# A change to a kernel

A Trainium2 kernel in raw Bass. Each change is traced through the code before it is run; then its result is given, and at the end why.

## The inputs

From the reference program:

~~~python
kernel_name = 'mk_conv_attn_hybrid_d2_conv_nhwc256_r4_683bda'
~~~

The reference program's inputs, by name, type and shape:

~~~text
x: float32 [16, 16, 16, 64]
L0_conv_Wi: float32 [64, 64]
L0_conv_bi: float32 [64]
L0_conv_Wl: float32 [64, 64]
L0_conv_bl: float32 [64]
L0_conv_Wg: float32 [64, 64]
L0_conv_bg: float32 [64]
L0_conv_Wo: float32 [64, 64]
L0_conv_bo: float32 [64]
L0_conv_gamma: float32 [64]
L0_conv_beta: float32 [64]
L1_attn_w_qkv: float32 [64, 192]
L1_attn_b_qkv: float32 [192]
L1_attn_w_proj: float32 [64, 64]
L1_attn_b_proj: float32 [64]
L1_ffn_W_gat: float32 [64, 16]
L1_ffn_att_src: float32 [4, 4]
L1_ffn_att_dst: float32 [4, 4]
L1_ffn_b_gat: float32 [16]
L1_ffn_ln_gamma: float32 [16]
L1_ffn_ln_beta: float32 [16]
L1_ffn_W1: float32 [4, 64, 128]
L1_ffn_b1: float32 [4, 128]
L1_ffn_W2: float32 [4, 128, 64]
L1_ffn_b2: float32 [4, 64]
L1_ffn_edge_index: int32 [2, 262144]
~~~

## The kernel

This version passes the check below. Parts that the changes do not touch are left out, as marked.

~~~python
from contextlib import ExitStack
import numpy as np
import concourse.bass as bass
from concourse import mybir
F32 = mybir.dt.float32
BF16 = mybir.dt.bfloat16
I32 = mybir.dt.int32
U16 = mybir.dt.uint16
ALU = mybir.AluOpType
ACT = mybir.ActivationFunctionType
AX = mybir.AxisListType
P = 128
B, HH, WW, C = 16, 16, 16, 64
U = 2
NP_ = HH * WW // U
T = B * HH * WW
COLS = T // U
CH = 512
NCH = COLS // CH
HEADS, D = 16, 4
# ... lines 21 to 25 left out
E_N = 262144
EXP = 4
FF = 128
GF = 16
PER = T // P
BUCKET = PER * T
EC = E_N // P
SEG, SEG_R = 128, 3
CAP = 184
SEG2_R = 5
L1N, L3N = EC // SEG * SEG_R * 8, 8 * SEG2_R * 8
USUAL = 160
# ... lines 38 to 43 stand in the diff
MCOLS = 4 + GF + 4 + 1
def shape_constants():
    def bf16_bits(x):
        return (np.ascontiguousarray(x, np.float32).view(np.uint32) >> 16).astype(np.uint16)
    r = np.arange(P)
    ident = np.eye(P, dtype=np.float32)
    pair = ((r[:, None] % C) // 2 == (r[None, :] % C) // 2).astype(np.float32) / (2 * HH * WW)
    mean = (r[:, None] // C == r[None, :] // C).astype(np.float32) / C
    ones3 = ((r % 32 >= 24) & (r % 32 < 27)).astype(np.float32)[:, None]
    f = np.float32
    upper = np.tile((r + 1) * f(BUCKET), (P, 1)).astype(f)
    lower = np.tile(r * f(BUCKET), (P, 1)).astype(f)
    cols = np.stack([r * BUCKET, r * PER, r % PER], 1).astype(f)
    cf = np.concatenate([ident, pair, mean, ones3, upper, lower, cols, np.tile(np.arange(PER), (P, 1)).astype(f)], 1)
    blocks = []
    for terms in (TERMS, TERMS_K):
        for g2 in range(2):
            m = np.zeros((P, P), np.float32)
            for j in range(4):
                for blk, term in enumerate(terms):
                    for d in range(D):
                        m[32 * term + 16 * g2 + D * j + d, 32 * j + blk * D + d] = 1
# ... lines 66 to 72 stand in the diff
    with ctx:
        def sb(name, shape, dt=F32):
            return ctx.enter_context(nc.sbuf_tensor(name, shape, dt))
        def sem(name):
            return ctx.enter_context(nc.semaphore(name))
        psum = ctx.enter_context(nc.psum_tensor("psum", [P, 8, CH], F32))
        ps = psum[:]
        lo = psum[:, 0:4, :].rearrange("p b c -> p (b c)")
        hi = psum[:, 4:8, :].rearrange("p b c -> p (b c)")
        cF = sb("cF", [P, 5 * P + 4 + PER])
        upper, lower = cF[:, 3 * P + 1:4 * P + 1], cF[:, 4 * P + 1:5 * P + 1]
        my_lower, my_first, my_j = (cF[:, 5 * P + 1 + n:5 * P + 2 + n] for n in range(3))
        jrow = cF[:, 5 * P + 4:5 * P + 4 + PER]
# ... lines 86 to 90 left out
        def part2(off, n, dt=F32):
            t = arena2[:, off:off + n]
            return t if dt == F32 else t.bitcast(dt)
# ... lines 94 to 98 left out
        wqkv = sb("wqkv", [P, 3 * C])
# ... lines 100 to 103 left out
        bv = sb("bv", [P, C])
        xtok = arena3[:, 0, :].rearrange("p (b c) -> p b c", b=B)
        xa = arena3[:, 1, :]
        work = sb("work", [P, 10, COLS])
        bufs = [work[:, n, :] for n in range(10)]
# ... lines 109 to 133 left out
        w2 = sb("w2", [P, EXP, C])
        b1c = sb("b1c", [P, EXP])
        b2b = sb("b2b", [P, EXP, C])
        ed = part2(0, 2048, I32)
        es = part2(2048, 2048, I32)
        key0, hl, ktmp = part2(4096, EC), part2(6144, EC, BF16).rearrange("p (s c) -> p s c", s=2), part2(8192, EC)
        high, low = part2(12800, EC, I32), arena3[:, 2, :].bitcast(I32)
        esf_ = part2(2048, EC)
# ... lines 142 to 144 left out
        cand = work[:, 7, 0:1024].rearrange("p (s q) -> p s q", s=8)
        kept2 = work[:, 7, 1024:1024 + L3N]
        upto = work[:, 8, 0:8 * CAP].rearrange("p (n b l) -> p n b l", n=4, b=2)
        excess = work[:, 8, 8 * CAP:8 * CAP + P]
        kept2_last = kept2.rearrange("p (n e) -> p n e", e=40)[:, :, 39]
        hl2 = part2(14880, EC, BF16).rearrange("p (s c) -> p s c", s=2)
        tail = work[:, 9, COLS - 1536:COLS]
        keys = work[:, 6, 0:CAP]
        dl = work[:, 6, CAP:2 * CAP]
        idx = sb("idx", [P, CAP], I32)
        idt = work[:, 5, 0:CAP].bitcast(I32)
        endf = wqkv[:, 0:CAP]
        endt = cF[0:LT, 3 * P + 1:5 * P + 1].rearrange("p (t b) -> p t b", t=2)
        over = sb("over", [P, 9])
        onehot = work[0:LT, 3:7, :].rearrange("p n (b j) -> p (n b) j", j=PER)
        onehott_all = work[:, 1:3, :].rearrange("p n c -> p (n c)")
        onehott = onehott_all[:, 0:PER * CAP // 2].bitcast(BF16).rearrange("p (b l) -> p b l", l=CAP)
        exs = work[0:LT, 0, :]
        dlb = work[:, 6, 2 * CAP:2 * CAP + CAP // 2].bitcast(BF16)
        gath = work[:, 7:10, :].rearrange("p n c -> p (n c)")[:, 0:CAP * NF].rearrange("p (l f) -> p l f", f=NF)
        ft = part2(0, 6144)[0:LT, :].rearrange("p (t f b) -> p t f b", t=2, f=NF)
        wm = part2(6144, 6400)[0:LT, :].rearrange("p (t b f) -> p t b f", t=2, f=MCOLS)
# ... lines 167 to 171 left out
        elog = part2(12544, 1024)[0:LT, :].rearrange("p (t h b) -> p t h b", t=2, h=4)
        emax = part2(13568, 1024)[0:LT, :].rearrange("p (t h b) -> p t h b", t=2, h=4)
# ... lines 174 to 177 left out
        ncl, pen4, srow = part2(17056, PER), part2(17088, PER), part2(17120, NF)
        st_den = sb("st_den", [P, PER, 4])
        hbt = ft_hbt = part2(13312, 768).rearrange("p (b u f) -> p b u f", b=B, u=U)
        oh = part2(0, (HB + LB) * HC, BF16).rearrange("p (n j c) -> p n j c", n=2, j=HB + LB)
# ... lines 182 to 187 stand in the diff
        fold = part2(12288, LB)
        dcr = part2(9728, 256).rearrange("p (b f) -> p b f", f=8)
        yb = arena3[:].rearrange("p n c -> p (n c)").rearrange("p (t e c) -> p t e c", t=B * U, e=EXP)
        fin = work[:, 0, :].rearrange("p (t c) -> p t c", c=C)
        gates = part2(1792, 128).rearrange("p (b e) -> p b e", e=EXP)
        gtok = part2(1920, 128).rearrange("p (b f) -> p b f", f=U * EXP)
# ... lines 194 to 196 left out
        hld = nc.dram_tensor("digits", [P, 2 * EC], BF16).ap()
        featd = nc.dram_tensor("node_columns", [NF, T], F32).ap()
        sumd = nc.dram_tensor("general_sums", [T, 4 + GF], F32).ap()
        GC = 8
        iota = part2(0, T)
        edi, esi = part2(T, EC, I32), part2(T + EC, EC, I32)
        edf, esf = part2(T + 2 * EC, EC), part2(T + 3 * EC, EC)
# ... lines 204 to 206 left out
        ohs = work[:, 0:8, :].rearrange("p n c -> p (n c)").bitcast(BF16).rearrange("p (c s) -> p c s", c=GC)
        pairs, absent, score, feat, prod = (work[:, 2 * n:2 * n + 2, :].rearrange("p n c -> p (n c)") for n in range(5))
        columns = work[0:NF, 0:2, :].rearrange("p n c -> p (n c)")
# ... lines 210 to 233 left out
        (ed_loaded, tab_stored, td_loaded, jp_loaded, dl_stored, dlb_loaded, fw_loaded) = (sem(n) for n in (
             "edges_loaded", "rows_stored", "td_loaded", "jp_loaded", "dl_stored", "dlb_loaded", "ffn_loaded"))
        weighed = sem("experts_weighed_by_vector")
        gates_turned, gtok_ready, scaled = (sem(n) for n in ("gates_in_token_rows", "token_gates_copied", "experts_scaled_by_scalar"))
        fold_ready, folded = sem("fold_ready"), sem("counts_folded")
        (slots_ready, slots_turned, over_ready, over_max, idx_ready, dl_turned, dl_used, hb_ready, hb_done, h_ready, h_used,
         cnt_done, f1_ready, hid_done, f2_ready, y_done) = (sem(n) for n in (
# ... lines 241 to 246 stand in the diff
             "merge_exp", "gates_done", "x2t_ready", "final_done", "onehot_done"))
        final_chain = sem("final_chain")
        own_sorted, upto_ready, upto_used = (sem(n) for n in ("own_sorted", "upto_ready", "upto_used"))
        ft_first = sem("first_half_copied")
# ... lines 251 to 257 stand in the diff
        tns_ready, exs_done = sem("chunk_staged"), sem("node_scores_copied")
        gathered = (sem("first_half_gathered"), sem("second_half_gathered"))
        pool_went_on = sem("pool_went_on")
        gch = sem("graph_chain")
        wext_done = sem("wext_done")
        class Steps:
            def __init__(self, eng, sem):
                self.eng, self.sem, self.n, self.base = eng, sem, 0, 0
            def step(self, ins):
                self.n += 1
                ins.then_inc(self.sem, 1)
            def wait(self):
                self.eng.wait_ge(self.sem, self.base + self.n)
            def link(self, ins):
                self.step(ins)
                self.wait()
# ... lines 274 to 291 left out
        def later(i, first):
            return not isinstance(i, int) or i > first
        def cs(c):
            return slice(c * CH, (c + 1) * CH)
        gt = gtok.rearrange("p b (u e) -> p (b u) e", e=EXP)
        block = ctx.enter_context(nc.Block())
        def by_node(rows, q):
            return rows[1024 * q:1024 * q + 1024, :].rearrange("(p j) f -> j p f", j=PER)
        @block.sync
        def _(sp):
# ... lines 302 to 306 left out
            for n, w in enumerate(("L0_conv_Wi", "L0_conv_Wg", "L0_conv_Wl", "L0_conv_Wo", "L1_attn_w_proj")):
                for u in range(U):
                    sp.dma_start(wbd[C * u:C * u + C, n, C * u:C * u + C], a[w]).then_inc(s_w, 16)
            for u in range(U):
                sp.dma_start(wqkv[C * u:C * u + C, :], a["L1_attn_w_qkv"]).then_inc(s_w, 16)
            sp.dma_start(cB.bitcast(U16), cb).then_inc(s_cb, 16)
            sp.wait_ge(hl_ready, 1)
            sp.dma_start(hld, hl.rearrange("p s c -> p (s c)")).then_inc(hl_stored, 16)
            sp.wait_ge(s_wo, NCH)
            for u in range(U):
                sp.dma_start(wext[C * u:C * u + C, 0:GF], a["L1_ffn_W_gat"]).then_inc(fw_loaded, 16)
                sp.dma_start(w1[C * u:C * u + C, :, :], a["L1_ffn_W1"].rearrange("e c f -> c e f")).then_inc(fw_loaded, 16)
            sp.dma_start(w2[:], a["L1_ffn_W2"].rearrange("e f c -> f e c")).then_inc(fw_loaded, 16)
            for e in range(EXP):
                sp.dma_start(b1c[:, e:e + 1], a["L1_ffn_b1"][e].rearrange("(f k) -> f k", k=1)).then_inc(fw_loaded, 16)
            for c in range(NCH):
                sp.wait_ge(s_tt, c + 1)
                cols = slice(2 * c * CH, 2 * (c + 1) * CH)
                for t in range(3):
                    for s_ in range(4):
                        sp.dma_start(stack[32 * t:32 * t + 32, s_, cols], flat_terms[32 * s_:32 * s_ + 32, t, cols]).then_inc(stacked[min(c, 1)], 16)
            sp.wait_ge(o_done, B)
            sp.dma_start(hl2.rearrange("p s c -> p (s c)"), hld).then_inc(hl_loaded, 16)
            sp.dma_start(part2(8192, 2048, U16), jpat).then_inc(jp_loaded, 16)
# ... lines 331 to 335 left out
            sp.dma_start(srow[:], tab[T - 1:T, :].broadcast_to([P, NF])).then_inc(td_loaded, 16)
            sp.wait_ge(idx_ready, 1)
            sp.dma_start(dld, dlb).then_inc(dl_stored, 16)
            sp.wait_ge(ln_out, 2 * NCH)
            sp.wait_ge(dl_stored, 16)
            for q in range(4):
                sp.dma_start(onehott[32 * q:32 * q + 32, :, :].rearrange("p b l -> p (b l)"),
                             dld[32 * q:32 * q + 32, :].rearrange("(a p) l -> a (p l)", a=1).broadcast_to([PER, PER * CAP])).then_inc(dlb_loaded, 16)
# ... lines 344 to 349 left out
        def _(pool):
            def largest():
                pool.wait_ge(over_ready, 1)
                pool.partition_all_reduce(over[:, 7:9], over[:, 5:7], P, bass.bass_isa.ReduceOp.max).then_inc(over_max, 1)
            gp = Steps(pool, pool_steps)
            def edge_keys():
                pool.wait_ge(ed_loaded, 32)
                gp.step(pool.tensor_scalar(ktmp, es, float(T - 1), float(4 * T * T), ALU.is_ge, ALU.mult))
                gp.link(pool.tensor_scalar(key0, ed, float(T), 1.0, ALU.mult, ALU.add))
                gp.step(pool.tensor_copy(esf_, es))
                gp.link(pool.tensor_tensor(key0, key0, ktmp, ALU.add))
                gp.link(pool.tensor_tensor(key0, key0, esf_, ALU.add))
                gp.link(pool.tensor_scalar(ktmp, key0, float(T * T), 1.0, ALU.is_lt, ALU.mult))
                pool.tensor_tensor(key0, key0, ktmp, ALU.mult).then_inc(keys_ready, 1)
                pool.wait_ge(keys_ready, 1)
# ... lines 365 to 372 stand in the diff
            pool.dma_start(bqk[:, :], a["L1_attn_b_qkv"][0:2 * C].rearrange("(c k) -> c k", k=1)).then_inc(s_rows, 16)
            pool.dma_start(bv[:, :], a["L1_attn_b_qkv"][2 * C:3 * C].rearrange("(k c) -> k c", k=1).broadcast_to([P, C])).then_inc(s_rows, 16)
            for n, w in enumerate(("L1_ffn_att_src", "L1_ffn_att_dst")):
                pool.dma_start(attb[:, n, :], a[w].rearrange("(a h) e -> a (h e)", a=1).broadcast_to([P, GF])).then_inc(s_rows, 16)
            for n, w in enumerate(("L1_ffn_b_gat", "L1_ffn_ln_gamma", "L1_ffn_ln_beta")):
                pool.dma_start(b16[:, n, :], a[w].rearrange("(a h) -> a h", a=1).broadcast_to([P, GF])).then_inc(s_rows, 16)
            pool.dma_start(b2b[:].rearrange("p e c -> p (e c)"), a["L1_ffn_b2"].rearrange("(a e) c -> a (e c)", a=1).broadcast_to([P, EXP * C])).then_inc(s_rows, 16)
# ... lines 380 to 387 left out
            def body(i, buf, one, two, three):
# ... lines 389 to 392 left out
                pool.tensor_copy(vstage[:, buf, :, :, 0:VW], v1[:, bass.ds(i * U, U), :, :]).then_inc(staged, 1)
            def keys_upto(pair):
# ... lines 395 to 398 left out
                for n in range(2):
                    gp.step(pool.tensor_scalar(upto[:, pair % 4, n, :], own, upper[:, 2 * pair + n:2 * pair + n + 1], None, ALU.is_le))
                gp.wait()
                pool.tensor_tensor(upto[:, pair % 4, :, :], upto[:, pair % 4, :, :],
                                   own.rearrange("p (n l) -> p n l", n=1).broadcast_to([P, 2, CAP]), ALU.mult).then_inc(upto_ready, 1)
# ... lines 404 to 412 left out
                pool.wait_ge(stacked[n], STACKED[n])
            pool.memset(rest, 0.0).then_inc(rest_zeroed, 1)
            pool.wait_ge(rest_zeroed, 1)
# ... lines 416 to 421 stand in the diff
            pool.wait_ge(idx_ready, 1)
            pool.wait_ge(tab_stored, 16)
            gather(0, LT, gathered[0])
            gather(LT, USUAL, gathered[1])
            with pool.If(longer > 0):
                gather(USUAL, CAP, rest_gathered)
# ... lines 428 to 438 stand in the diff
                pool.dma_start(esi, a["L1_ffn_edge_index"][0].rearrange("(p c) -> p c", p=P)).then_inc(ge_loaded, 16)
                pool.wait_ge(gcol_copied, 2)
                pool.dma_start(featd, columns).then_inc(gcol_stored, 16)
                pool.wait_ge(gcol_stored, 16)
                with pool.Fori(0, T // P, 1) as t:
                    pool_wait((gcounted, t + 1))
                    pool.dma_start(grow, tab[bass.ds(t * P, P), :]).then_inc(grow_loaded, 16)
                    for h in range(4):
                        pool_wait((ghead_done, t * 4 + h + 1))
                        pool.dma_start(score, featd[GF + h:GF + h + 1, :].broadcast_to([P, T])).then_inc(gscore_loaded, 16)
                        for e in range(4):
                            pool_wait((gfeat_done, t * GF + 4 * h + e + 1))
                            pool.dma_start(feat, featd[4 * h + e:4 * h + e + 1, :].broadcast_to([P, T])).then_inc(gfeat_loaded, 16)
                    pool_wait((gsum_ready, t + 1))
                    pool.dma_start(sumd[bass.ds(t * P, P), :], gsum).then_inc(gsum_stored, 16)
# ... lines 454 to 458 left out
        def _(pe):
# ... lines 460 to 469 left out
            for w in range(3):
                if w == 2:
                    pe.wait_ge(s_act, NCH)
                for c in range(NCH):
                    pe.matmul(ps[:, 4 * (w % 2) + c, :], wbd[:, w, :], xn[:, c * CH:(c + 1) * CH],
# ... lines 475 to 607 left out
            for c in range(NCH):
                pe.wait_ge(ln_out, NCH + c + 1)
                for b in range(4 * c, 4 * c + 4):
                    for u in range(U):
                        mm = pe.matmul(ps[:, u, b * NF:(b + 1) * NF], tn[C * u:C * u + C, b * P:(b + 1) * P],
                                       wext[C * u:C * u + C, :], start=True, stop=True)
            mm.then_inc(hb_ready, 1)
            pe.wait_ge(idx_ready, 1)
            for n, src in enumerate((dl, endf)):
                for t in range(2):
                    mm = pe.transpose(ps[0:LT, 6, (2 * n + t) * P:(2 * n + t + 1) * P], src[:, t * LT:(t + 1) * LT], ident)
            mm.then_inc(dl_turned, 1)
            pe.wait_ge(fw_loaded, 16 * 9)
            def up(i, e):
                n = 8 * i + 2 * e
                if e == 0:
# ... lines 624 to 629 stand in the diff
                    pe.matmul(ps[:, 4 * (e % 2) + u, :], w1[C * u:C * u + C, e, :], tns[C * u:C * u + C, :],
                              start=True, stop=True).then_inc(f1_ready, 1)
            def down(i, m):
                e, u, n = m // 2, m % 2, 8 * i + m
# ... lines 634 to 642 stand in the diff
                for c in range(HC):
                    r = slice(LB * (c % 4), LB * (c % 4) + LB)
                    mm = pe.matmul(ps[r, 7, 0:HB], oh[:, buf, HB:HB + LB, c], oh[:, buf, 0:HB, c],
                                   start=first and c < 4, stop=last and c >= HC - 4)
                mm.then_inc(h_used, 1)
            def chunk(i, first, last):
                up(i, 0)
                for m in range(8):
# ... lines 651 to 653 left out
                    count(i * 16 + 2 * m, 0, first and m == 0, False)
# ... lines 655 to 662 left out
            def turn(t):
                pe.wait_ge(gathered[t], 16 * (LT, USUAL - LT)[t])
                if t:
                    pe.wait_ge(lists_gathered, 1)
                for f in range(NF - 4):
                    mm = pe.transpose(ps[0:LT, f // 4, (f % 4) * P:(f % 4 + 1) * P], gath[:, t * LT:(t + 1) * LT, f], ident)
                mm.then_inc(ft_ready, 1)
            pe.wait_ge(y_done, 8 * NCH)
# ... lines 671 to 674 left out
            for t in range(2):
                for p in range(32):
                    for part in range(3):
                        mm = pe.matmul(ps[:, (t * 32 + p) // 16, p % 16 * 32:(p % 16 + 1) * 32],
                                       ot_all[:, p * CAP + t * LT:p * CAP + t * LT + P],
# ... lines 680 to 684 left out
            for t in range(2):
                for h in range(4):
                    mm = pe.transpose(ps[0:LT, 5 + t, h * P:(h + 1) * P], mseg[:, h, t * LT:(t + 1) * LT], ident)
# ... lines 688 to 731 left out
        def _(act):
            for n, w in enumerate(("L0_conv_bi", "L0_conv_bg", "L0_conv_bl", "L0_conv_gamma", "L0_conv_beta", "L0_conv_bo", "L1_attn_b_proj")):
                for u in range(U):
                    act.dma_start(bcol[C * u:C * u + C, n:n + 1], a[w].rearrange("(c k) -> c k", k=1)).then_inc(s_b, 16)
# ... lines 736 to 741 left out
            for c in range(NCH):
                act.wait_ge(s_z, c + 1)
                act.activation(inp[:, c * CH:(c + 1) * CH], ps[:, c, :], ACT.Silu, bias=bcol[:, BI:BI + 1]).then_inc(s_act, 1)
            for c in range(NCH):
                act.wait_ge(s_z, NCH + c + 1)
                act.activation(gate[:, c * CH:(c + 1) * CH], ps[:, 4 + c, :], ACT.Silu, bias=bcol[:, BG:BG + 1]).then_inc(s_act, 1)
            la_v = la[:].rearrange("p (n a) -> p a n", a=B)
            lb_v = lb[:].rearrange("p (a c h) -> p a h c", a=B, c=8)
            for c in range(NCH):
                act.wait_ge(s_z, 2 * NCH + c + 1)
                src = ps[:, c, :]
                act.activation(sq[:, c * CH:(c + 1) * CH], src, ACT.Sigmoid, scale=-1.0, bias=bcol[:, NBL:NBL + 1]).then_inc(s_act, 1)
# ... lines 754 to 772 left out
            act.wait_ge(s_rows, 16 * 8)
            for c in range(NCH):
                for u in range(U):
                    act.wait_ge(s_qk, 2 * c + u + 1)
                    act.activation(qkf[:, u, c * CH:(c + 1) * CH], ps[:, 4 * u + c, :], ACT.Identity, bias=bqk[:, 0:1]).then_inc(s_qkf, 1)
            def take(i, buf, s):
                act.wait_ge(ex_ready, i * 4 + s + 1)
                dst = qke[:, buf, s // 2, 2 * (s % 2):2 * (s % 2) + 2, :].rearrange("p g q -> p (g q)")
                if s < 2:
                    act.copy(dst, ps[:, 7, :]).then_inc(qke_ready, 1)
                else:
                    act.activation(dst, ps[:, 7, :], ACT.Identity, bias=ones3).then_inc(qke_ready, 1)
            def body(i, buf, one, two, three):
                for m in range(8):
                    if two:
# ... lines 788 to 791 left out
                        if m == 4:
# ... lines 793 to 795 left out
                            act.copy(ots[:, 0:2, :].rearrange("p g q -> p (g q)"), ps[:, 6, :]).then_inc(oe_done, 1)
                    if three and m % 2:
                        take(i + 1, (buf + 1) % 3, m // 2)
                if two:
                    act.wait_ge(pv_done, (i - 1) * 8 + 8)
                    act.copy(ots[:, 2:4, :].rearrange("p g q -> p (g q)"), ps[:, 6, :]).then_inc(oe_done, 1)
# ... lines 802 to 804 left out
            for c in (1, 3):
                act.wait_ge(s_ot, c + 1)
                act.copy(xc[:, cs(c)], ps[:, c, :]).then_inc(s_ote[1], 1)
            layernorm(2)
            act.wait_ge(hb_ready, 1)
            for u in range(U):
                act.copy(hbt[:, :, u, :], ps[:, u, 0:B * NF].rearrange("p (b f) -> p b f", b=B)).then_inc(hb_done, 1)
            act.wait_ge(fw_loaded, 16 * 9)
            def hidden(i, m):
                n = 8 * i + m
                if m == 0:
                    if later(i, 0):
                        act.wait_ge(f1_ready, n)
                    act.copy(tns, tn[:, bass.ds(i * CH, CH)]).then_inc(tns_ready, 1)
                act.wait_ge(f1_ready, n + 1)
                if m >= 4 or later(i, 0):
                    act.wait_ge(f2_ready, n - 3)
                act.activation(hid[:, m % 4, :], ps[:, 4 * (m // 2 % 2) + m % 2, :], ACT.Gelu, bias=b1c[:, m // 2:m // 2 + 1]).then_inc(hid_done, 1)
            ybv = yb.rearrange("p (b u) e c -> p b u e c", u=U)
            def expert_out(i, m):
                act.wait_ge(f2_ready, 8 * i + m + 1)
                act.copy(ybv[:, bass.ds(i * 4, 4), m % 2, m // 2, :], ps[:, 2 + m % 2, 0:4 * C].rearrange("p (t c) -> p t c", c=C)).then_inc(y_done, 1)
            def experts(i):
                for m in range(8):
                    hidden(i, m)
# ... lines 830 to 835 stand in the diff
                for k in range(2):
                    act.wait_ge(mg_in, n * 2 + k + 1)
                    act.activation(dtmp[k], dtmp[k], ACT.Exp).then_inc(mg_out, 1)
            act.wait_ge(ft_ready, 1)
            act.wait_ge(cnt_done, 1)
            act.copy(ft[:, 0, 0:GF + 4, :].rearrange("p f b -> p (f b)"), ps[0:LT, 0:5, :].rearrange("p b c -> p (b c)")).then_inc(ft_first, 1)
            exps(0)
            act.wait_ge(ft_ready, 2)
            act.copy(ft[:, 1, 12:20, :].rearrange("p f b -> p (f b)"), ps[0:LT, 3:5, :].rearrange("p b c -> p (b c)")).then_inc(ft_done, 1)
            for half in range(2):
                bs = slice(64 * half, 64 * half + 64)
                for t in range(2):
                    act.wait_ge(lg_done, 2 * half + t + 1)
                    act.activation(wm[:, t, bs, 0:4].rearrange("p b h -> p h b"), elog[:, t, :, bs], ACT.Exp).then_inc(lg_exp, 1)
# ... lines 850 to 856 left out
            st = [part2(1024 + 32 * n, 32) for n in range(6)]
            sc = part2(1280, 128).rearrange("p (b e) -> p b e", e=4)
            act.wait_ge(mg_in, 4)
# ... lines 860 to 866 stand in the diff
                    for e in (2, 3):
                        ins = act.mul(yb[:, t, e, :], yb[:, t, e, :], gt[:, t, e:e + 1])
                ins.then_inc(scaled, 1)
        @block.vector
        def _(v):
            def link(ins):
                chain[0] += 1
                ins.then_inc(dch, 1)
                v.wait_ge(dch, chain[0])
# ... lines 876 to 882 left out
            def rounds(first, last, n, outs, ins_):
                for r in range(first, last):
# ... lines 885 to 891 left out
            def sort_runs(first, last):
                rounds(0, SEG_R, SEG_R, [kept[:, 24 * n:24 * n + 24] for n in range(first, last)],
                       [key0[:, SEG * n:SEG * n + SEG] for n in range(first, last)])
            def sort_own(first, last):
                rounds(first, last, CAP // 8, [own], [kept])
# ... lines 897 to 900 left out
            v.tensor_tensor(xc[:].rearrange("p (b n) -> p b n", b=B), xa[:].rearrange("p (b n) -> p b n", b=B),
                            ps[:, 4, 0:B].rearrange("p (b k) -> p b k", k=1).broadcast_to([P, B, NP_]), ALU.subtract).then_inc(s_gc, 1)
# ... lines 903 to 908 left out
            v.tensor_tensor(xn[:].rearrange("p (b n) -> p b n", b=B), xc[:].rearrange("p (b n) -> p b n", b=B),
                            s16[:, 0, :].rearrange("p (b k) -> p b k", k=1).broadcast_to([P, B, NP_]), ALU.mult).then_inc(s_xn, 1)
# ... lines 911 to 913 left out
            v.tensor_single_scalar(high, ed, 5, ALU.logical_shift_right).then_inc(digits_split, 1)
            v.tensor_single_scalar(low, ed, LB - 1, ALU.bitwise_and).then_inc(digits_split, 1)
# ... lines 916 to 938 left out
            for b in range(B):
                ins = v.tensor_tensor(nat4(inp, b), xc[:].rearrange("p (h c a) -> p a h c", a=B, c=8)[:, b, :, :], per4(sq, b), ALU.add)
                if b % 4 == 3:
                    ins.then_inc(ln_in, 1)
                else:
                    chain[0] += 1
                    ins.then_inc(dch, 1)
            v.wait_ge(dch, chain[0])
            v.wait_ge(ln_in, NCH)
            def layernorm(k, out, last, aside=lambda: None):
                src = (inp, x1, x1)[k]
                for c in range(NCH):
                    v.wait_ge(ln_mean, k * NCH + c + 1)
                    v.tensor_tensor(xc[:, cs(c)], src[:, cs(c)], ps[:, c, :], ALU.subtract).then_inc(ln_cent, 1)
# ... lines 953 to 970 left out
            layernorm(1, tn, lambda c, ins: ins.then_inc(ln_out, 1), last_runs)
            sort_own(0, 4)
            for c in range(NCH):
                v.wait_ge(s_qkf, 2 * c + 2)
                full, left = (x[:, :, cs(c)].rearrange("p u (b n) -> p u b n", b=4) for x in (qkf, qkr))
# ... lines 976 to 979 left out
                v.tensor_tensor(t3, left, t2, ALU.subtract).then_inc(s_tt, 1)
            v.wait_ge(s_v, 1)
            v.wait_ge(s_rows, 16 * 8)
            v1v = v1[:].rearrange("p (b u) h v -> p b u h v", u=U)
            for u in range(U):
                for k in range(2):
                    for b in range(8):
                        ins = v.tensor_tensor(v1v[:, 8 * k + b, u, :, 0:D],
                                              ps[:, 4 * u + k, b * C:(b + 1) * C].rearrange("p (h d) -> p h d", d=D),
                                              bv[:].rearrange("p (h d) -> p h d", d=D), ALU.add)
                        if (u, k, b) != (1, 1, 7):
                            chain[0] += 1
                            ins.then_inc(dch, 1)
            v.wait_ge(dch, chain[0])
            ins.then_inc(s_v1, 1)
# ... lines 995 to 1013 left out
            def sort_bucket(first, last):
                rounds(first, last, CAP // 8, [keys], [kept2])
            def fold_scores():
                v.wait_ge(fw_loaded, 16 * 9)
                v.wait_ge(s_rows, 16 * 8)
                for n in range(2):
                    g.link(v.tensor_tensor(attt[:, n, :], wext[:, 0:GF], attb[:, n, :], ALU.mult))
                    ins = v.reduce_sum(wext[:, GF + 4 * n:GF + 4 * n + 4], attt[:, n, :].rearrange("p (h e) -> p h e", h=4), AX.X)
                    if n:
                        ins.then_inc(wext_done, 1)
                    else:
                        g.step(ins)
            def aside(i, m):
# ... lines 1027 to 1032 left out
                        if m == 5:
                            v.memset(gone[:, 3:4], 0.0).then_inc(own_sorted, 1)
                elif i < B - 3:
                    if slot_pair(i, m) is not None:
# ... lines 1037 to 1042 stand in the diff
                    n = 8 * (i - (B - 3)) + m
                    if n < 4 * SEG2_R:
                        sort_sixteens(n % 4, n // 4)
                    else:
                        sort_bucket(n - 4 * SEG2_R, n - 4 * SEG2_R + 1)
            def finish_lists():
# ... lines 1049 to 1059 left out
                g.link(v.tensor_scalar(dl[:], idt, my_first, None, ALU.subtract))
                g.link(v.tensor_scalar(endf[:], keys[:], 0.0, -1000.0, ALU.is_equal, ALU.mult))
                g.link(v.tensor_tensor(dl[:], dl[:], endf[:], ALU.add))
                g.step(v.tensor_copy(dlb, dl))
# ... lines 1064 to 1077 stand in the diff
                    for h in range(HEADS):
                        v.wait_ge(s1_ready, i * 16 + h + 1)
                        v.reduce_max(mx[:, h, :], ps[:, h % 2, :].rearrange("p (u k) -> p u k", u=U), AX.X).then_inc(mx_done, 1)
                        if h % 2 and h < HEADS - 1:
# ... lines 1082 to 1092 left out
                    for qt in range(U):
                        v.tensor_tensor(val(1, qt), val(0, qt), part(0, qt), ALU.subtract).then_inc(mxc, 1)
# ... lines 1095 to 1098 left out
                    v.tensor_tensor(part(2, 0), val(1, 0), part(1, 0), ALU.subtract).then_inc(mxc, 1)
                    v.tensor_tensor(part(2, 1), val(1, 1), part(1, 1), ALU.subtract).then_inc(mxc, 1)
# ... lines 1101 to 1104 left out
                    for b in range(2):
                        v.tensor_tensor(q2[:, 2 * b:2 * b + 2, :].rearrange("p g q -> p (g q)"), ps[:, b, :],
                                        qke[:, buf, 0, 2 * b:2 * b + 2, :].rearrange("p g q -> p (g q)"), ALU.add).then_inc(q2_ready, 1)
                    aside(i, 7)
                if two:
# ... lines 1110 to 1113 left out
                    for qt in range(U):
                        v.wait_ge(rd_done, j_ * 3 + 2 + qt)
                        ins = v.tensor_tensor(o[:, bass.ds(j_, 1), qt, :].rearrange("p a (h d) -> p (a h) d", d=D), pvv[qt][:, :, 0:D],
                                              rden[:, qt, :].rearrange("p (h k) -> p h k", k=1).broadcast_to([P, HEADS, D]), ALU.mult)
                        ins.then_inc((rd_done, o_done)[qt], 1)
# ... lines 1119 to 1129 left out
                v.scalar_tensor_tensor(x1[:, cs(c)], ps[:, c, :], bcol[:, BP:BP + 1], x1[:, cs(c)], ALU.add, ALU.add).then_inc(ln_in, 1)
            layernorm(2, tn, lambda c, ins: ins.then_inc(ln_out, 1), lambda: sort_bucket(14, 18))
            sort_bucket(18, CAP // 8)
            finish_lists()
# ... lines 1134 to 1155 stand in the diff
            heads4 = lambda t: t.rearrange("p b (h k) -> p b h k", k=1).broadcast_to([P, PER, 4, 4])
            def old_maxima():
                g.link(v.tensor_tensor(dtmp[3], st_m[:], d4, ALU.add))
                leaky(dtmp[4], dtmp[3])
            def rescale(m_new):
                g.link(v.tensor_tensor(dtmp[3], m_new, d4, ALU.add))
                leaky(dtmp[5], dtmp[3])
                v.tensor_tensor(dtmp[0], dtmp[4], dtmp[5], ALU.subtract).then_inc(mg_in, 1)
            def merge_row(n, row, counts):
                g.link(v.tensor_scalar(pen4[:], counts, 0.0, -BIG, ALU.is_le, ALU.mult))
                g.link(v.tensor_tensor(dtmp[6], row[:, GF:GF + 4].rearrange("p (b h) -> p b h", b=1).broadcast_to([P, PER, 4]),
                                       pen4[:].rearrange("p (b h) -> p b h", h=1).broadcast_to([P, PER, 4]), ALU.add))
# ... lines 1168 to 1172 left out
                v.tensor_tensor(dtmp[1], dtmp[4], dtmp[5], ALU.subtract).then_inc(mg_in, 1)
                v.wait_ge(mg_out, n * 2 + 2)
                g.step(v.tensor_copy(st_m[:], dtmp[7]))
                g.link(v.tensor_tensor(dtmp[1], dtmp[1], counts.rearrange("p (b h) -> p b h", h=1).broadcast_to([P, PER, 4]), ALU.mult))
                g.step(v.tensor_tensor(st_den[:], st_den[:], dtmp[0], ALU.mult))
                g.step(v.tensor_tensor(st_num[:].rearrange(gf, h=4), st_num[:].rearrange(gf, h=4), heads4(dtmp[0]), ALU.mult))
                g.link(v.tensor_tensor(dbig.rearrange(gf, h=4), row[:, 0:GF].rearrange("p (b h e) -> p b h e", b=1, h=4).broadcast_to([P, PER, 4, 4]),
# ... lines 1180 to 1187 left out
            g.link(v.tensor_copy(ncl[:], ps[:, 5, 0:PER]))
            merge_row(0, srow, ncl[:])
            g.step(v.memset(dcp, 0.0))
            g.step(v.memset(onehott_all[:, PER * CAP // 2:PER * CAP // 2 + P], 0.0))
            g.step(v.tensor_copy(dc[:, :, 0:4], d4))
            g.link(v.tensor_copy(dc[:, :, 4:8], st_m[:]))
            quarters = [(slice(32 * q, 32 * q + 32), q) for q in range(4)]
# ... lines 1195 to 1197 left out
            for r_, q in quarters:
                g.step(v.tensor_tensor(dcr[r_], dc[r_], dcp[r_, 0, :, q, :], ALU.subtract))
# ... lines 1200 to 1203 left out
            for r_, q in quarters:
                g.step(v.tensor_tensor(dcp[r_, 2, :, q, :], dcr[r_], dcp[r_, 1, :, q, :], ALU.subtract))
# ... lines 1206 to 1212 left out
            v.tensor_copy(exs, lo[0:LT, :]).then_inc(exs_done, 1)
            for t in range(2):
                g.step(v.tensor_copy(wm[:, t, :, 8 + GF], endt[:, t, :]))
            for t in range(2):
                v.wait_ge(gathered[t], 16 * (LT, USUAL - LT)[t])
# ... lines 1218 to 1221 left out
            for h in range(4):
                ins = v.tensor_tensor_scan(mseg[:, h, ::-1], r2[:, ::-1], fscan[:, h, ::-1], 0.0, ALU.add, ALU.max)
                if h < 3:
                    g.step(ins)
            ins.then_inc(seg_ready, 1)
            v.wait_ge(ft_ready, 2)
            v.tensor_copy(ft[:, 1, 0:12, :].rearrange("p f b -> p (f b)"), ps[0:LT, 0:3, :].rearrange("p b c -> p (b c)")).then_inc(ft_done, 1)
            v.wait_ge(ft_ready, 3)
            v.tensor_copy(ft[:, :, GF + 4:NF, :].rearrange("p t f b -> p t (f b)"), ps[0:LT, 5:7, :]).then_inc(ft_done, 1)
# ... lines 1231 to 1234 left out
            for half in range(2):
# ... lines 1236 to 1249 left out
                for t in range(2):
                    v.tensor_tensor(el[:, t], el[:, t], em[:, t], ALU.subtract).then_inc(lg_done, 1)
            for half in range(2):
# ... lines 1253 to 1256 left out
                v.wait_ge(lg_exp, 2 * half + 2)
# ... lines 1258 to 1278 left out
            with v.If(overflow(v) > 0):
# ... lines 1280 to 1283 left out
                for n, s_ in enumerate((ghead_done, gfeat_done, goh_used)):
                    v.memset(gsig[:, n:n + 1], 0.0).then_inc(s_, 1)
# ... lines 1286 to 1297 left out
                with v.Fori(0, T // P, 1) as t:
                    gg.base, gg.n = t * GSTEPS, before
                    with v.Fori(0, EC // GC, 1) as n:
                        v.wait_ge(goh_used, t * (EC // GC) + n + 1)
                        for c in range(GC):
                            v.tensor_scalar(ohd[:, c, :], iota[:, 0:P], edf[:, bass.ds(n * GC + c, 1)], None, ALU.is_equal)
                            ins = v.tensor_scalar(ohs[:, c, :], iota, esf[:, bass.ds(n * GC + c, 1)], None, ALU.is_equal)
                        ins.then_inc(goh_ready, 1)
                    v.wait_ge(goh_used, t * (EC // GC) + EC // GC + 1)
# ... lines 1307 to 1315 left out
                    for h in range(4):
# ... lines 1317 to 1321 left out
                        v.tensor_scalar(score, score, gmax, None, ALU.subtract).then_inc(glog_ready, 1)
# ... lines 1323 to 1343 left out
            row16 = lambda n: b16[:, n, :].rearrange("p (b f) -> p b f", b=1).broadcast_to([P, PER, GF])
# ... lines 1345 to 1351 left out
            g.link(v.tensor_tensor(nrm, nrm, col(st[0]).broadcast_to([P, PER, GF]), ALU.subtract))
# ... lines 1353 to 1357 left out
            g.link(v.tensor_tensor(nrm, nrm, col(st[2]).broadcast_to([P, PER, GF]), ALU.mult))
# ... lines 1359 to 1365 left out
            for f in range(EXP):
                n_e = EXP - 1 - f
                if n_e:
                    g.step(v.tensor_tensor(cm[:, :, f + 1:EXP], sc[:, :, f:f + 1].broadcast_to([P, PER, n_e]), sc[:, :, f + 1:EXP], ALU.is_ge))
                if f:
                    g.step(v.tensor_tensor(cm[:, :, 0:f], sc[:, :, f:f + 1].broadcast_to([P, PER, f]), sc[:, :, 0:f], ALU.is_gt))
# ... lines 1372 to 1375 left out
            v.tensor_tensor(sc, sc, col(st[3]).broadcast_to([P, PER, EXP]), ALU.subtract).then_inc(mg_in, 1)
# ... lines 1377 to 1380 left out
            v.tensor_tensor(gates[:], sc, col(st[4]).broadcast_to([P, PER, EXP]), ALU.mult).then_inc(gates_done, 1)
            v.wait_ge(gates_turned, 1)
            for u in range(U):
# ... lines 1384 to 1390 stand in the diff
                v.tensor_tensor(yb[:, r, 0:2, :], yb[:, r, 0:2, :],
                                gt[:, r, 0:2].rearrange("p t (e c) -> p t e c", c=1).broadcast_to([P, 8, 2, C]), ALU.mult).then_inc(weighed, 1)
            def combine(k):
                r = slice(8 * k, 8 * k + 8)
                v.wait_ge(weighed, k + 1)
                v.wait_ge(scaled, k + 1)
                v.tensor_tensor(yb[:, r, 0:2, :], yb[:, r, 0:2, :], yb[:, r, 2:4, :], ALU.add).then_inc(final_chain, 1)
                v.wait_ge(final_chain, 2 * k + 1)
                v.tensor_tensor(yb[:, r, 0, :], yb[:, r, 0, :], yb[:, r, 1, :], ALU.add).then_inc(final_chain, 1)
                v.wait_ge(final_chain, 2 * k + 2)
                v.tensor_tensor(fin[:, r, :], yb[:, r, 0, :], ps[:, k, :].rearrange("p (t c) -> p t c", c=C), ALU.add).then_inc(final_done, 1)
# ... lines 1402 to 1406 left out
def kernel(**inputs):
# ... lines 1408 to 1411 left out
    given = {**inputs, **dict(zip(("cf", "cb", "jpat"), shape_constants()))}
    for name, value in given.items():
        value = np.ascontiguousarray(value)
        arrays[f"in_{name}_dram"] = value
        args[name] = nc.dram_tensor(f"in_{name}_dram", list(value.shape), mybir.dt.from_np(value.dtype), kind="ExternalInput").ap()
    out = nc.dram_tensor("out_dram", [B, HH, WW, C], F32, kind="ExternalOutput").ap()
    build(nc, args, args["cf"], args["cb"], args["jpat"], out)
    result = run_bass_kernel_spmd(nc, [arrays], core_ids=[0])
    return result.results[0]["out_dram"]
~~~

## The check

Each version is built for the chip and then run in the instruction-level simulator with its race detector on. The run must end, and the outputs must be finite and agree with the reference within bounds. A version can fail by a data race, a semaphore race, a deadlock, NaN or inf, wrong values, a read of memory that it has not written, or a refusal by the build. The simulator fills memory that was never written with NaN and refuses most reads of bytes that still belong to an earlier tile. The race detector takes semaphore waits and drains, with what follows from them, as order. Queue order serves between TensorE's matmuls and transposes, except in the row-tile case below; on another engine it does not order a compute instruction's write after an earlier compute instruction's read, whatever the distance. It also counts as data races, when nothing orders them, two engines on one PSUM bank and 32-partition quadrant, reads included; two matmuls from different row tiles of one tiling mode into one bank and quadrant; and two Pool instructions in which different Q7 cores both read or both write the same 16 partitions, the cores being counted from each operand's start partition. A wait on an engine's compute instruction covers its earlier compute instructions. Most reads of SBUF or PSUM bytes last written under another tensor's name are refused, padding included.

## Change 1, to the kernel above

~~~diff
--- before.py
+++ after.py
@@ -38,6 +38,7 @@
 LT = CAP // 2
 NF = GF + 8
 HB, LB, HC = 128, 32, 32
+DIG = 1.0
 NBLK = EC // HC
 BIG = 1e30
 N_STORE = 4
@@ -66,7 +67,7 @@
             blocks.append(m)
     blocks.append(ident)
     cb = bf16_bits(np.concatenate(blocks, 1))
-    jpat = bf16_bits(np.tile(np.repeat(np.arange(HB), HC), (P, 1)))
+    jpat = bf16_bits(np.tile(np.repeat(DIG + np.arange(HB), HC), (P, 1)))
     return cf, cb, jpat
 def build(nc, a, cf, cb, jpat, out):
     ctx = ExitStack()
@@ -182,6 +183,12 @@
         jp = part2(8192, 2048, BF16).rearrange("p (j c) -> p j c", j=HB)
         hid = part2(10240, 2048).rearrange("p (n c) -> p n c", n=4)
         cnt = part2(12416, HB)
+        pdig = psum[:, 6, :].bitcast(BF16).rearrange("p (s c) -> p s c", s=2)
+        pdig_w = psum[:, 6, :].rearrange("p (s c) -> p s c", s=2)
+        dlt = work[0:LT, 0, 0:2 * P]
+        b2_terms = b2b[:].rearrange("p e c -> p (e c)")[:, 0:P].bitcast(BF16).rearrange("p (e c) -> p e c", e=EXP)
+        b2_ones = b2b[:].rearrange("p e c -> p (e c)")[:, P:P + 64].bitcast(BF16)
+        hl2_w = part2(14880, EC).rearrange("p (s c) -> p s c", s=2)
         tns = part2(12544, CH)
         dcp = part2(8192, 3 * 1024 // 2, BF16).rearrange("p (t b q f) -> p t b q f", t=3, q=4, f=8)
         gone = sb("gone", [P, 4])
@@ -241,6 +248,8 @@
              "slots_ready", "slots_turned", "over_ready", "over_max", "idx_ready", "dl_turned", "dl_used", "hb_ready",
              "hb_done", "h_ready", "h_used", "cnt_done", "f1_ready", "hid_done", "f2_ready", "y_done"))
         hl_ready, hl_stored, hl_loaded = sem("digits_ready"), sem("digits_stored"), sem("digits_loaded")
+        digits_staged = sem("digits_staged")
+        lists_copied, bias_chain, bias_ready = sem("list_columns_copied"), sem("bias_chain"), sem("bias_terms_ready")
         (seg_ready, ft_ready, ft_done, ex2_ready, lg_ready, lg_done, w_ready, sums_ready, mg_in, mg_out, gates_done,
          x2t_ready, final_done, oneh) = (sem(n) for n in (
              "seg_ready", "ft_ready", "ft_done", "ex2_ready", "lg_ready", "lg_done", "w_ready", "sums_ready", "merge_in",
@@ -251,7 +260,7 @@
         s_rows = sem("rows_loaded")
         digits_split = sem("digits_split")
         keys_ready, pool_steps = sem("keys_ready"), sem("pool_steps")
-        biased, lg_exp = sem("biased"), sem("weights_done")
+        lg_exp = sem("weights_done")
         rest_zeroed, rest_gathered, lists_gathered = (sem(n) for n in ("rest_zeroed", "rest_gathered", "lists_gathered"))
         vstage_zeroed = sem("vstage_zeroed")
         cand_copied = sem("slots_copied")
@@ -365,8 +374,8 @@
             def edge_digits():
                 gp.step(pool.tensor_scalar(ktmp, esf_, float(T - 1), 512.0, ALU.is_lt, ALU.mult))
                 pool.wait_ge(digits_split, 2)
-                gp.step(pool.tensor_copy(hl[:, 1, :], low))
-                gp.link(pool.tensor_copy(high.bitcast(F32), high))
+                gp.step(pool.tensor_scalar(hl[:, 1, :], low, 1.0, DIG, ALU.mult, ALU.add))
+                gp.link(pool.tensor_scalar(high.bitcast(F32), high, 1.0, DIG, ALU.mult, ALU.add))
                 pool.tensor_tensor(hl[:, 0, :], high.bitcast(F32), ktmp, ALU.add).then_inc(hl_ready, 1)
             edge_keys()
             edge_digits()
@@ -416,6 +425,8 @@
             largest()
             def gather(first, last, done):
                 for l in range(first, last):
+                    if l % 2 == 0 and 2 <= l <= 2 * NBLK:
+                        pool.wait_ge(h_ready, l // 2)
                     pool.indirect_dma_start(gath[:, l, :], None, tab, bass.IndirectOffsetOnAxis(ap=idx[:, l:l + 1], axis=0)).then_inc(done, 16)
             pool.wait_ge(many_ready, 1)
             longer = pool.value_load(many[0:1, 1:2], min_val=0, max_val=1)
@@ -428,11 +439,6 @@
                 pool.wait_ge(rest_gathered, 16 * (CAP - USUAL))
             pool.memset(over[:, 0:1], 0.0).then_inc(lists_gathered, 1)
             pool.wait_ge(s_rows, 16 * 8)
-            pool.wait_ge(y_done, 8 * NCH)
-            for k in range(4):
-                r = slice(8 * k, 8 * k + 8)
-                pool.tensor_tensor(yb[:, r, :, :], yb[:, r, :, :], b2b[:].rearrange("p (t e) c -> p t e c", t=1).broadcast_to([P, 8, EXP, C]),
-                                   ALU.add).then_inc(biased, 1)
             with pool.If(overflow(pool) > 0):
                 pool.wait_ge(gen_start, 1)
                 pool.dma_start(edi, a["L1_ffn_edge_index"][1].rearrange("(p c) -> p c", p=P)).then_inc(ge_loaded, 16)
@@ -624,6 +630,7 @@
                     pe.wait_ge(tns_ready, i + 1)
                     if i == 0:
                         pe.wait_ge(hb_done, 2)
+                        pe.wait_ge(bias_ready, 3)
                 if n >= 4:
                     pe.wait_ge(hid_done, n - 2)
                 for u in range(U):
@@ -634,9 +641,10 @@
                 pe.wait_ge(hid_done, n + 1)
                 if m >= 2 or later(i, 0):
                     pe.wait_ge(y_done, n - 1)
+                pe.matmul(ps[:, 2 + m % 2, 0:4 * C], b2_ones[0:96], b2_terms[0:96, e:e + 1, :].broadcast_to([96, 4, C]), start=True, stop=False)
                 for t in range(4):
                     mm = pe.matmul(ps[:, 2 + m % 2, t * C:(t + 1) * C], hid[:, m % 4, t * P:(t + 1) * P], w2[:, e, :],
-                                   start=True, stop=True)
+                                   start=False, stop=(t == 3))
                 mm.then_inc(f2_ready, 1)
             def count(blk, buf, first, last):
                 pe.wait_ge(h_ready, blk + 1)
@@ -830,6 +838,9 @@
                     if m:
                         expert_out(i, m - 1)
                 expert_out(i, 7)
+            act.wait_ge(dl_turned, 1)
+            act.copy(endt[:].rearrange("p t b -> p (t b)"), ps[0:LT, 6, 2 * P:4 * P]).then_inc(lists_copied, 1)
+            act.copy(dlt, ps[0:LT, 6, 0:2 * P]).then_inc(lists_copied, 1)
             for i in range(NCH):
                 experts(i)
             def exps(n):
@@ -860,7 +871,6 @@
             act.activation(st[2], st[1], ACT.Sqrt).then_inc(mg_out, 1)
             act.wait_ge(mg_in, 5)
             act.activation(sc, sc, ACT.Exp).then_inc(mg_out, 1)
-            act.wait_ge(biased, 4)
             act.wait_ge(gtok_ready, 2)
             for k in range(N_STORE):
                 for t in range(8 * k, 8 * k + 8):
@@ -1037,6 +1047,8 @@
                         bucket_slots(slot_pair(i, m))
                     elif n == 3:
                         fold_scores()
+                    elif n == 7:
+                        split_bias()
                     elif n == 8 * (B - 5) - 1:
                         slots_end()
                 elif i >= B - 3:
@@ -1064,14 +1076,33 @@
                 g.link(v.tensor_tensor(endf[:, 0:CAP - 1], dl[:, 0:CAP - 1], dl[:, 1:CAP], ALU.not_equal))
                 v.memset(endf[:, CAP - 1:CAP], 1.0).then_inc(idx_ready, 1)
                 v.wait_ge(idx_ready, 1)
-            def one_hots():
-                v.wait_ge(dl_turned, 1)
-                v.wait_ge(dl_stored, 16)
-                g.step(v.tensor_copy(endt[:].rearrange("p t b -> p (t b)"), ps[0:LT, 6, 2 * P:4 * P]))
-                v.tensor_tensor(onehot, ps[0:LT, 6, 0:2 * P].rearrange("p (b j) -> p b j", j=1).broadcast_to([LT, 2 * P, PER]),
-                                jrow[0:LT, :].rearrange("p (b j) -> p b j", b=1).broadcast_to([LT, 2 * P, PER]), ALU.is_equal).then_inc(oneh, 1)
+            def list_one_hots(k):
+                if k == 0:
+                    v.wait_ge(dl_stored, 16)
+                r = slice(64 * k, 64 * k + 64)
+                v.tensor_tensor(onehot[:, r, :], dlt[:, r].rearrange("p (b j) -> p b j", j=1).broadcast_to([LT, 64, PER]),
+                                jrow[0:LT, :].rearrange("p (b j) -> p b j", b=1).broadcast_to([LT, 64, PER]), ALU.is_equal).then_inc(oneh, 1)
+            def list_one_hots_by_bucket():
                 v.wait_ge(dlb_loaded, 64)
                 v.tensor_scalar(onehott, onehott, my_j, None, ALU.is_equal).then_inc(oneh, 1)
+            def split_bias():
+                v.wait_ge(s_rows, 16 * 8)
+                full = b2b[0:96].rearrange("p e c -> p (e c)")
+                first, second, third = (work[0:96, 1, 128 * n:128 * n + 128].bitcast(BF16) for n in range(3))
+                left = work[0:96, 1, 512:768]
+                v.tensor_copy(first, full).then_inc(bias_chain, 1)
+                v.wait_ge(bias_chain, 1)
+                v.tensor_tensor(left, full, first, ALU.subtract).then_inc(bias_chain, 1)
+                v.wait_ge(bias_chain, 2)
+                v.tensor_copy(second, left).then_inc(bias_chain, 1)
+                v.wait_ge(bias_chain, 3)
+                v.tensor_tensor(third, left, second, ALU.subtract).then_inc(bias_chain, 1)
+                v.wait_ge(bias_chain, 4)
+                v.memset(b2_terms[0:96], 0.0).then_inc(bias_chain, 1)
+                v.memset(b2_ones[0:96], 1.0).then_inc(bias_chain, 1)
+                v.wait_ge(bias_chain, 6)
+                for n, term in enumerate((first, second, third)):
+                    v.tensor_copy(b2_terms[32 * n:32 * n + 1].rearrange("p e c -> p (e c)"), term[32 * n:32 * n + 1]).then_inc(bias_ready, 1)
             def body(i, buf, one, two, three):
                 j_ = i - 1
                 if one:
@@ -1134,22 +1165,32 @@
             def one_hot_block(blk, buf):
                 if later(blk, 1):
                     v.wait_ge(h_used, blk - 1)
+                if blk % 16 == 0:
+                    if blk:
+                        v.wait_ge(h_ready, blk)
+                    v.tensor_copy(pdig_w, hl2_w[:, :, blk * HC // 2:blk * HC // 2 + CH // 2]).then_inc(digits_staged, 1)
+                    v.wait_ge(digits_staged, blk // 16 + 1)
+                here = slice(blk % 16 * HC, blk % 16 * HC + HC)
                 for s_, (first, n) in enumerate(((0, HB), (HB, LB))):
-                    ins = v.tensor_tensor(oh[:, buf, first:first + n, :],
-                                          hl2[:, s_, bass.ds(blk * HC, HC)].rearrange("p (j c) -> p j c", j=1).broadcast_to([P, n, HC]),
-                                          jp[:, 0:n, :], ALU.is_equal)
+                    ins = v.tensor_tensor(oh[:, buf, first:first + n, :], jp[:, 0:n, :],
+                                          pdig[:, s_, here].rearrange("p (j c) -> p j c", j=1).broadcast_to([P, n, HC]),
+                                          ALU.is_equal)
                     ins.then_inc((oneh, h_ready)[s_], 1)
             def chunk(i):
                 for m in range(16):
+                    if m == 6:
+                        list_one_hots(i)
+                    if m == 12 and i == 1:
+                        list_one_hots_by_bucket()
                     one_hot_block(i * 16 + m, m % 2)
             v.reduce_sum(fold[:], ident.rearrange("p (q m) -> p m q", m=LB), AX.X).then_inc(fold_ready, 1)
             v.wait_ge(jp_loaded, 16)
             v.wait_ge(hl_loaded, 16)
+            v.wait_ge(lists_copied, 2)
             for i in range(NCH):
                 chunk(i)
             v.wait_ge(h_used, NBLK)
             v.tensor_copy(cnt, ps[:, 7, 0:HB]).then_inc(cnt_done, 1)
-            one_hots()
             def leaky(dst, src):
                 g.link(v.scalar_tensor_tensor(dst, src, 0.2, src, ALU.mult, ALU.max))
             d4 = td[:, :, GF + 4:NF]
@@ -1384,7 +1425,7 @@
                 v.tensor_copy(gtok.rearrange("p (q b) (u e) -> p u q b e", q=4, u=U)[:, u],
                               ps[:, 4:8, u * 16:(u + 1) * 16].rearrange("p q (b e) -> p q b e", e=EXP)).then_inc(gtok_ready, 1)
             v.wait_ge(gtok_ready, 2)
-            v.wait_ge(biased, 4)
+            v.wait_ge(y_done, 8 * NCH)
             v.wait_ge(x2t_ready, 1)
             def weigh(k):
                 r = slice(8 * k, 8 * k + 8)
~~~

### Trace

1. The hunks in order.
- `DIG = 1.0`, and `jpat` becomes 1..128.
- New views: `pdig`/`pdig_w` (PSUM bank 6), `dlt` (`work[0:LT, 0, 0:256]`), `b2_terms`/`b2_ones` (inside `b2b`), `hl2_w`.
- New semaphores `digits_staged`, `lists_copied`, `bias_chain`, `bias_ready`; `biased` goes.
- Pool adds DIG to both digits; `gather` waits on `h_ready`; the Pool bias add and its `y_done` wait go.
- PE: `up` waits on `bias_ready`; `down` gains a bias matmul and accumulates in banks 2 and 3.
- ACT copies bank 6 into `endt` and `dlt`; its `biased` wait goes.
- DVE: `split_bias` at n == 7; `one_hots` is split and moved into `chunk`; digits are staged in bank 6; `biased` is replaced by `y_done`.

2. Digits. For destinations below `T`, high 0..127 and low 0..31 become 1..128 and 1..32, exact in bf16, and match `jp[:, 0:n]`. High plus 512 is at least 513 and rounds to no less than 512, above every `jp` value. The counts are unchanged.

3. Staging. `pdig_w` is [P, 2, 256] fp32, a 4-byte PSUM write. `hl2_w` is [P, 2, 1024]; the slices start at blk·16 = 0, 256, 512, 768 and the last ends at 1024. A pair of bf16 digits read as fp32 has a nonzero upper half because of DIG, so it is a normal number and copies exactly. `here` runs 0..512 in `pdig`. The compare has one PSUM input. Can the copy at blk 16 overtake reads of blk 15? `v.wait_ge(h_ready, blk)` closes that, and `digits_staged` 1..4 orders the reads after each copy.

4. Bank 6, other engines. PE transposes, `dl_turned`, ACT copies, `lists_copied` 2, then DVE: a chain. ACT's earlier `ots` copies precede the increments of `lists_copied`. The experts use banks 0, 1, 4, 5 (`up`), 2, 3 (`down`) and 7 (`count`). PE's next write of banks 5 and 6 follows its own wait `h_ready` 64 in the last `count`. No conflict shows.

5. ACT's write of `endt` overlays `upper` and `lower` in `cF`, and `dlt` lies in `work[:, 0]`. Their earlier printed readers (Pool `keys_upto`, DVE `finish_lists`) feed `idx_ready`, which precedes `dl_turned`. DVE reads `dlt` after `lists_copied` 2.

6. Moved one-hots. `onehot[:, r]` for k = 0..3 is `work[0:LT, 3 + k]`. k = 2 overwrites `idt` and k = 3 overwrites `keys`, `dl`, `dlb`. `dl` was read by PE (covered through `lists_copied`), `dlb` by the SP DMA (`dl_stored` 16 at k == 0), and DVE's own reads precede `v.wait_ge(idx_ready, 1)`. The home of `tn` is left out; k = 0 now runs while ACT still reads `tn`, which cannot be checked. `oneh` increments total 64 + 4 + 1 = 69 against 64 + 1 + 1 = 66; no printed line waits on `oneh`, and `exs_done` follows all of them on DVE.

7. Gather pacing. l = 2 waits `h_ready` 1, l = 92 waits 46, l = 128 waits 64 = NBLK, the final value. DVE's blocks depend on `h_used`, and the printed `count` waits only on `h_ready`. `turn` comes after `y_done`. `dlb_loaded` depends on `ln_out` and `dl_stored`. No cycle appears.

8. `split_bias`. The chain counts 1..6 and each step waits. The memsets of `b2_terms` (fp32 columns 0:128 of `b2b`) follow `bias_chain` 4, which covers the reads of `full`. `b2_ones` is columns 128:192, 128 bf16. The single-partition copies start at 0, 32 and 64, with input and output on the same partition; `bias_ready` reaches 3. The scratch is `work[0:96, 1, 0:768]`; which attention buffer owns `work[:, 1]` is left out. The later DMA into `onehott` waits for `ln_out` 8, which covers it. The definition of n at this branch is left out.

9. `down`. Shapes: lhsT [96, 128], rhs [96, 4, 64] with a zero step, output [128, 256]. The Trainium skill page "PSUM — Partial Sum Buffer" states that a starting matmul clears the written-bits of the bank and sets those it writes, so the four `start=False` matmuls add onto the bias. The three terms sum in fp32. Is the K = 96 matmul another row tile than the K = 128 ones? Both start at partition 0, tile position row 0, so TensorE queue order serves. The wait `y_done` n − 1 precedes the bias matmul: n = 2 waits 1, n = 31 waits 30, the previous reader of that bank.

10. Waits lost with the Pool block. DVE gains `y_done` 32 before `weigh`. ACT gains nothing: `act.wait_ge(biased, 4)` is simply removed, and `act.mul(yb[:, t, e, :], yb[:, t, e, :], ...)` reads and rewrites bytes that ACT's `expert_out` wrote. The last is `expert_out(3, 7)`: tokens with u = 1, b 12..15, e = 3, so t = 25..31 odd. Queue order on ACT is not relied on; what is needed is a chain back to ACT from `y_done` 32 or from a later ACT compute instruction's increment, or an explicit drain on ACT.

11. The chain. PE has `pe.wait_ge(y_done, 8 * NCH)` directly after the definition of `turn`, before left-out lines. `ft_ready` is incremented by `turn` and by a third site. `turn` writes banks 0..4 (f // 4 for f < 20), which include banks 2 and 3 that `expert_out` reads, and `turn` cannot be called before it is defined, so its calls follow that wait. ACT waits `ft_ready` 1 and 2 before the multiplies. `gtok_ready` 2 also follows `gates_turned`, later on PE. The suspicion closes at `act.wait_ge(ft_ready, 1)`.

12. Pool without its `y_done` wait. What follows is the `If(overflow)` branch, opened by `pool.wait_ge(gen_start, 1)`. `esf_`, `edi` and the rest are touched only behind it. The gathers write `gath` in `work[:, 7:10]`, as before, only later.

13. DVE against Pool. `cnt` copy and `merge_row` formerly followed `one_hots` waits `dl_turned`, `dl_stored`, `dlb_loaded`; all three are now met earlier, in or before `chunk`. DVE's read of `endt` is covered by `lists_copied` 2. The memset of `onehott_all` at column 2944 onward lies beyond `onehott`.

14. Weighing. The printed lines show no certain fault. The riskiest new accesses are ACT's in-place multiply of `yb` without `biased`, closed by `pe.wait_ge(y_done, 8 * NCH)` and `act.wait_ge(ft_ready, 1)`, and the restaging of bank 6, closed by `v.wait_ge(h_ready, blk)`. Open points rest on unprinted lines: any waits on `oneh`, the owners of `work[:, 0]`, `work[:, 1]` and `work[:, 3:7]`, and the detector's view of the 96-row matmul. A race there is the likeliest alternative, but the forecast is a pass.

Verdict before the run: it passes the check (chance of passing: 62 in 100).

### Result

The version passed the check. It also gave the right result on a Trainium2 chip.

## Why change 1 passed

A near version failed with a data race:

~~~text
PsumBankConflict: PSUM bank conflict (core 0): DVE READ(psum) and the earlier Activation WRITE(psum) both use PSUM bank 6, partitions 0-31, and nothing orders them: the earlier instruction is Activation instruction #324 and engine DVE is only synchronized with Activation instructions through #323.
Prior Instruction I-7412 : ACT TensorCopy out=[dt.float32@psum_set+3328:[[4096, 128], [1, 256]]] in=[dt.float32@arena2_set+15008:[[17152, 128], [1024, 2], [1, 128]]]  update:S[digits_staged]++1
[cut]
~~~

From that version to this one (the hunks that bear on the fault; 2 others are left out):

~~~diff
--- before.py
+++ after.py
@@ -184,6 +184,6 @@
         hid = part2(10240, 2048).rearrange("p (n c) -> p n c", n=4)
         cnt = part2(12416, HB)
-        pdig = [psum[:, 6, n * 256:(n + 1) * 256].bitcast(BF16).rearrange("p (s c) -> p s c", s=2) for n in range(2)]
-        pdig_w = [psum[:, 6, n * 256:(n + 1) * 256].rearrange("p (s c) -> p s c", s=2) for n in range(2)]
+        pdig = psum[:, 6, :].bitcast(BF16).rearrange("p (s c) -> p s c", s=2)
+        pdig_w = psum[:, 6, :].rearrange("p (s c) -> p s c", s=2)
         dlt = work[0:LT, 0, 0:2 * P]
         b2_terms = b2b[:].rearrange("p e c -> p (e c)")[:, 0:P].bitcast(BF16).rearrange("p (e c) -> p e c", e=EXP)
@@ -830,8 +830,4 @@
                 act.activation(hid[:, m % 4, :], ps[:, 4 * (m // 2 % 2) + m % 2, :], ACT.Gelu, bias=b1c[:, m // 2:m // 2 + 1]).then_inc(hid_done, 1)
             ybv = yb.rearrange("p (b u) e c -> p b u e c", u=U)
-            def stage_digits(n):
-                if n > 1:
-                    act.wait_ge(h_ready, 8 * (n - 1))
-                act.copy(pdig_w[n % 2], hl2_w[:, :, n * P:(n + 1) * P]).then_inc(digits_staged, 1)
             def expert_out(i, m):
                 act.wait_ge(f2_ready, 8 * i + m + 1)
@@ -842,16 +838,8 @@
                     if m:
                         expert_out(i, m - 1)
-                    if m == 1 and i > 0:
-                        stage_digits(2 * i + 1)
-                    if m == 5 and i < NCH - 1:
-                        stage_digits(2 * i + 2)
                 expert_out(i, 7)
             act.wait_ge(dl_turned, 1)
             act.copy(endt[:].rearrange("p t b -> p (t b)"), ps[0:LT, 6, 2 * P:4 * P]).then_inc(lists_copied, 1)
             act.copy(dlt, ps[0:LT, 6, 0:2 * P]).then_inc(lists_copied, 1)
-            act.wait_ge(lists_copied, 2)
-            act.wait_ge(hl_loaded, 16)
-            for n in range(2):
-                stage_digits(n)
             for i in range(NCH):
                 experts(i)
@@ -1179,10 +1166,13 @@
                 if later(blk, 1):
                     v.wait_ge(h_used, blk - 1)
-                if blk % 8 == 0:
-                    v.wait_ge(digits_staged, blk // 8 + 1)
-                here = slice(blk % 8 * HC, blk % 8 * HC + HC)
+                if blk % 16 == 0:
+                    if blk:
+                        v.wait_ge(h_ready, blk)
+                    v.tensor_copy(pdig_w, hl2_w[:, :, blk * HC // 2:blk * HC // 2 + CH // 2]).then_inc(digits_staged, 1)
+                    v.wait_ge(digits_staged, blk // 16 + 1)
+                here = slice(blk % 16 * HC, blk % 16 * HC + HC)
                 for s_, (first, n) in enumerate(((0, HB), (HB, LB))):
                     ins = v.tensor_tensor(oh[:, buf, first:first + n, :], jp[:, 0:n, :],
-                                          pdig[blk // 8 % 2][:, s_, here].rearrange("p (j c) -> p j c", j=1).broadcast_to([P, n, HC]),
+                                          pdig[:, s_, here].rearrange("p (j c) -> p j c", j=1).broadcast_to([P, n, HC]),
                                           ALU.is_equal)
                     ins.then_inc((oneh, h_ready)[s_], 1)
@@ -1197,4 +1187,5 @@
             v.wait_ge(jp_loaded, 16)
             v.wait_ge(hl_loaded, 16)
+            v.wait_ge(lists_copied, 2)
             for i in range(NCH):
                 chunk(i)
~~~

The place where the near version broke was PSUM bank 6, which the change turns into a staging area for digits. The deciding rule is the check's: two engines on one bank and 32-partition quadrant race unless a wait orders them, even on disjoint columns. The Trainium skill page "PSUM — Partial Sum Buffer" states the same collision for trn2, so it agrees with the message.

The near version split the bank into `psum[:, 6, n * 256:(n + 1) * 256]` and let ACT's `stage_digits` fill one half while DVE read the other. The message names I-7412, an ACT write at `psum_set+3328` = 6·512 + 256, the second half; its source `arena2_set+15008` is 14880 + 128, so it is `stage_digits(1)`. At blk 0 `v.wait_ge(digits_staged, blk // 8 + 1)` waits for 1, covering only the first copy: through #323, not #324.

This version gives staging and compares to DVE alone. `v.wait_ge(lists_copied, 2)` before the chunks orders ACT's two reads of bank 6 before DVE's first write; `v.wait_ge(h_ready, blk)` at blk 16, 32, 48 orders each restaging after the earlier compares; `v.wait_ge(digits_staged, blk // 16 + 1)` orders the compares after the copy. This version with any one of these waits taken out: not run.

The trace in hindsight. Steps 3 and 4 decided it: the chain `dl_turned`, `lists_copied` 2, then DVE alone on bank 6, with `h_ready` and `digits_staged` around each restaging. Step 13 is false in one point: the diff shows the `cnt` copy before the removed `one_hots()` call, so only what came after that call, `merge_row` included, formerly followed its waits. Step 12 is wrong about `esf_`, which Pool's `edge_keys` and `edge_digits` use long before the branch. Step 5 counts `finish_lists` among the printed readers, but its printed lines read neither `upper`, `lower` nor `work[:, 0]`. None of these changes the forecast. Steps 6 and 8 rested on left-out lines (homes of `tn` and `work[:, 1]`) and said so; step 11 inferred where `turn` is called; step 4 took the last `count` from unprinted lines; step 9 judged the 96-row matmul from its start partition. The pass settles, for the detector, the overlays in `work`, the 96-row matmul and ACT's multiply of `yb` without `biased`; the chip run gave right values.

To carry over. When a change stages data in a PSUM bank, list every engine touching that bank and quadrant and find a wait ordering each cross-engine pair; double-buffering by column halves of one bank does not separate two engines.
